# Eight-batch transformer block with layer norm, attention and quantised gated feed-forward

A Trainium2 kernel in raw Bass, and a series of changes to it. Each change is traced through the code, then its result is given.

For each of eight batches the tensor engine's `tok` multiplies four image tiles into PSUM banks 0 to 3, and the scalar engine's `copy_h` moves them into `h_all`, whose fifth tile per batch is loaded text. The vector engine normalises each batch into `xn`, the tensor engine transposes it into banks 4 to 7, `split_x` stores the high half in `X`, and `low_x` stores the low half. Attention then runs in slots through two `work` buffers, guarded by `work_full` and `work_free`; a second normalisation and a quantised feed-forward follow. Each engine runs its own instruction stream, and semaphore counts alone order the engines against each other. Some counts are seeded: `act.sem_inc(h_copied, 4)` marks banks 0 to 3 as free for the first batch.

## The inputs

The reference program's inputs, by name, type and shape:

~~~text
x: float32 [8, 512, 256, 4]
txt: float32 [8, 128, 256]
L0_tok_weight: float32 [256, 4]
L0_tok_weighted_sum: float32 [256, 256]
L0_attn_W_Q: float32 [16, 64, 256]
L0_attn_b_Q: float32 [16, 64]
L0_attn_W_K: float32 [16, 64, 256]
L0_attn_b_K: float32 [16, 64]
L0_attn_W_V: float32 [16, 64, 256]
L0_attn_b_V: float32 [16, 64]
L0_attn_W_O: float32 [16, 256, 64]
L0_attn_b_O: float32 [256]
L0_ffn_w_gate: float32 [768, 256]
L0_ffn_w_up: float32 [768, 256]
L0_ffn_w_down: float32 [256, 768]
~~~

## The kernel

This version passes the check below. Parts that the changes do not touch are left out, as marked.

~~~python
import concourse.bass as bass
from concourse import mybir
from contextlib import ExitStack
F32, F16, I16, U16 = mybir.dt.float32, mybir.dt.float16, mybir.dt.int16, mybir.dt.uint16
I32, U32 = mybir.dt.int32, mybir.dt.uint32
ALU = mybir.AluOpType
ACT = mybir.ActivationFunctionType
AX = mybir.AxisListType
RMAX = bass.bass_isa.ReduceOp.max
B = 8
T_IMG, T_TXT = 512, 128
T = T_IMG + T_TXT
TT = T // 128
HT = T // 2
D = 256
KT = D // 128
DC = 4
HEADS, DH = 16, 64
HD = HEADS * DH
PAIRS = HEADS // 2
F = 768
FT = F // 128
BLK = 32
NBLK = FT * D // BLK
LN_EPS = 1e-5
QMAX16, QMAX4 = 32767.0, 7.0
W_SCALE = 8.0
M_UNIT = 32768.0
RING = 4
LEAD = 4
UNITS = B * FT
GC = 1024
NG = FT * B * T // GC
DT = 4
ND = B * TT // DT
class Ready:
    def __init__(self, eng, sem, base=0):
        self.eng, self.sem, self.base, self.n = eng, sem, base, 0
    def __call__(self, ins, wait=True):
        self.n += 1
        ins.then_inc(self.sem, 1)
        if wait:
            self.eng.wait_ge(self.sem, self.base + self.n)
def build(nc, xT, txt, ws, wb, wq, wk, wv, wo, bq, bk, bv, bo, w_up, w_gate, w_down, out):
    ctx = ExitStack()
    with ctx:
        sem = lambda name: ctx.enter_context(nc.semaphore(name))
        start = 16512
        end = 229344
        at = [start]
        def place(name, shape, dt, where=None):
            where = at if where is None else where
            n = mybir.dt.size(dt)
# ... lines 54 to 88 left out
        XB = 2 * KT * T
        x_at = at[0]
        X = place("X", [128, B * XB], F16)
# ... lines 92 to 131 left out
        G = place("G", [128, FT, B * T], F32, a)
# ... lines 133 to 151 left out
        ps = ctx.enter_context(nc.psum_tensor("ps", [128, 8, 512], F32))
# ... lines 153 to 156 left out
        h_dram = nc.dram_tensor("h_scratch", [B, TT, 128, D], F32, kind="Internal").ap()
        u_dram = nc.dram_tensor("u_scratch", [128, FT * B * T], F32, kind="Internal").ap()
        S_SCORE, S_OUT, S_X, S_XI, S_U, S_UM, S_G, S_GM, S_T, S_TM, S_O, S_OM, S_Y, S_TMP, S_RED, S_ALL = (
# ... lines 160 to 191 left out
        def n_prob(S, u, h):
            return 20 * (S + 1) + 2 * u + h + 1
        def n_av(S, u):
            return 10 * (S + 1) + u + 1
        def n_sum(S, u, h=1):
            half, j = divmod(u, TT)
            return 16 * (S + 1) + half * 8 + (max(j, 1) - 1) * 2 + h + 1
        def back(S, u, n):
            return (S, u - n) if u >= n else (S - 1, u - n + 10)
        START = [("Q", 0, 0), ("K", 0, 1)] + [("max", k, (1 + k) % 2) for k in range(10)] + [("row", 0, 1), ("Q", 1, 0)]
        TAIL = [("inv", 0, 1), ("sum", 0, 0), ("inv", 1, 0), ("O", 0, 1), ("O", 1, 0), ("O", 2, 1), ("O", 3, 0), ("O", 4, 1),
                ("L", 0, 0), ("L", 1, 1), ("L", 2, 0), ("L", 3, 1), ("L", 4, 0)]
        def counted(order, x, upto=None):
            n = 0
            for name, k, y in order:
                n += x == y
                if (name, k) == upto:
                    break
            return n
        def finishing(s):
            return min(s, 2) if isinstance(s, int) else 2
        def slot_base(x, b, s, last=False):
            per_slot = 8 if x == 0 else 7
            short = (3 if x == 0 else 0)
            per_batch = 8 * per_slot - short + counted(TAIL, x)
            skipped = (0 if s < 7 else (1 - x if s == 7 else 7)) if last else 0
            before = (0, 6)[s] if x == 0 and isinstance(s, int) and s < 2 else per_slot * s - short
            return counted(START, x) + per_batch * b + before - skipped
        def n_work(b, s, use, i=0, last=False):
            x0, x1 = slot_base(0, b, s, last), slot_base(1, b, s, last)
            if use == "sum":
# ... lines 223 to 231 left out
            return 1, x1 + 1
        def n_tail(b, last, use, i):
            x = {(name, k): y for name, k, y in TAIL}[use, i]
            return x, slot_base(x, b, 8, last) + counted(TAIL, x, (use, i))
        def n_start(use, i=0):
            x = {(name, k): y for name, k, y in START}[use, i]
            return x, counted(START, x, (use, i))
        TAIL_AFTER_SUM = counted(TAIL, 0) - counted(TAIL, 0, ("sum", 0))
# ... lines 240 to 250 left out
        def _(sp):
            sp.dma_start(ws_sb[:, :, :], ws.rearrange("(k p) o -> p k o", p=128)).then_inc(ws_loaded, 16)
            sp.dma_start(wb_sb[:, :, :], wb.rearrange("d o -> (d o)").unsqueeze(0).to_broadcast([128, DC * D]).rearrange("p (d o) -> p d o", d=DC)
                         ).then_inc(wb_loaded, 16)
            for i in range(4):
                sp.dma_start(xbuf[i][:, :, :, :], xT[0, i]).then_inc(x_loaded[i], 16)
            with sp.Fori(1, B) as b:
                for i in range(4):
                    sp.wait_ge(tok_done, 4 * (b - 1) + i + 1)
                    sp.dma_start(xbuf[i][:, :, :, :], xT[bass.ds(b, 1), i].rearrange("a p k d t -> (a p) k d t")
                                 ).then_inc(x_loaded[i], 16)
            sp.wait_ge(h_stored, 16 * B)
            sp.wait_ge(work_full[0], 1)
            with sp.Fori(0, B) as b:
                sp.wait_ge(h2_stored, 16 * b)
                sp.dma_start(h2[:, :, :], h_dram[bass.ds(b, 1)].rearrange("a j p d -> p (a j) d")).then_inc(h_loaded, 16)
                sp.wait_ge(xn2_ready, TT * (b + 1))
                sp.dma_start(h_dram[bass.ds(b, 1)].rearrange("a j p d -> p (a j) d"), h2[:, :, :]).then_inc(h2_stored, 16)
            with sp.Fori(0, B) as b:
                for f in range(FT):
                    sp.wait_ge(unit_copied, 3 + UNITS + FT * b + f + 1)
                    sp.dma_start(u_dram[:, bass.ds(b * T + f * B * T, T)], ubuf[f % 3][:, :]
                                 ).then_inc(u_stored[f % 3], 16)
            for k in range(3):
                sp.wait_ge(u_stored[k], 16 * 2 * B)
            sp.wait_ge(unit_done, 2 * UNITS)
            for k in range(2):
                sp.dma_start(uin[k][:, :], u_dram[:, k * GC:(k + 1) * GC]).then_inc(u_loaded[k], 16)
            with sp.Fori(1, NG // 2) as c:
                for k in range(2):
                    sp.wait_ge(uq_ready, 2 * (c - 1) + k + 1)
                    sp.dma_start(uin[k][:, :], u_dram[:, bass.ds(c * 2 * GC + k * GC, GC)]).then_inc(u_loaded[k], 16)
            hd = h_dram.rearrange("b j p d -> (b j) p d")
            sp.wait_ge(scales_ready, 3)
            sp.wait_ge(h2_stored, 16 * B)
            with sp.Fori(0, ND // 2) as c:
                for k in range(2):
                    sp.wait_ge(y_ready, DT * (2 * c + k))
                    sp.dma_start(hin[k][:, :, :], hd[bass.ds(c * 2 * DT + k * DT, DT)].rearrange("j p d -> p j d")
                                 ).then_inc(hin_loaded[k], 16)
        @block.gpsimd
        def _(pool):
            pool.memset(ident[:, :], 0.0).then_inc(const_ready, 1)
            pool.memset(ident16[:, :], 0.0).then_inc(const_ready, 1)
            pool.wait_ge(const_ready, 2)
            for m in (ident, ident16):
                pool.affine_select(out=m[:, :], in_=m[:, :], compare_op=ALU.not_equal, fill=1.0, base=0,
                                   pattern=[[-1, 128]], channel_multiplier=1).then_inc(ident_ready, 1)
            pool.wait_ge(amax_ready, 1)
            pool.partition_all_reduce(amax_all[:, 0:7], amax[:, 0:7], 128, RMAX).then_inc(amax_reduced, 1)
            bo_b = bo_row[:, :].unsqueeze(1).to_broadcast([128, TT, D])
            pool.wait_ge(bias_loaded, 96)
            with pool.Fori(0, B) as b:
                pool.wait_ge(xn_ready, TT * (b + 1))
                hb = h_all[:, bass.ds(b * TT, TT), :]
                pool.tensor_tensor(hb, hb, bo_b, ALU.add).then_inc(bo_added, 1)
                pool.wait_ge(bo_added, b + 1)
                pool.dma_start(h_dram[bass.ds(b, 1)].rearrange("a j p d -> p (a j) d"), hb).then_inc(h_stored, 16)
            pool.wait_ge(h_stored, 16 * B)
            pool.wait_ge(work_full[0], 1)
            pool.sem_inc(sum_done, 16)
            def pool_slot(b, s, par, last):
                S = 8 * b + s
                for half in range(2):
                    for j in range(1, TT):
                        for h in range(2):
                            u = half * TT + j
                            dst = psum_p[:, h, half * HT:(half + 1) * HT]
                            pool.wait_ge(prob_ready, n_prob(S, u, h))
                            if j == 1:
                                if half == 0 and h == 0:
                                    if isinstance(s, int) and s == 0:
                                        pool.wait_ge(work_full[0], slot_base(0, b, 0) - TAIL_AFTER_SUM)
                                    else:
                                        pool.wait_ge(work_full[0], n_work(b, s, "sum", last=last)[1])
                                src = probs[:, (10 * par + u - 1) % RING, h, :]
                            else:
                                pool.wait_ge(sum_done, n_sum(S, u - 1, h))
                                src = dst
                            pool.tensor_tensor(dst, src, probs[:, (10 * par + u) % RING, h, :], ALU.add).then_inc(sum_done, 1)
            pool_slot.eng = pool
            with pool.Fori(0, B - 1) as b:
                slots(pool_slot, b, False)
            slots(pool_slot, B - 1, True)
            def all_max(k):
                width = 2 if k == 2 else 1
                pool.wait_ge(red_ready, k + 1)
                pool.partition_all_reduce(sc[:, 18 + 2 * k:18 + 2 * k + width], sc[:, 30:30 + width], 128, RMAX).then_inc(red_done, 1)
            all_max(0)
            all_max(1)
            with pool.Fori(0, UNITS // 2) as c:
                for k in range(2):
                    n = 2 * c + k
                    pool.wait_ge(sg_ready, n + 1)
                    pool.wait_ge(p_ready, n + 1)
                    pool.sem_inc(sq_start, 1)
                    pool.tensor_scalar(sq[k][:, :], sg[k][:, :], 65536.0, 1.0, ALU.mult, ALU.mult).then_inc(sq_ready, 1)
            all_max(2)
            all_max(3)
        @block.tensor
        def _(pe):
            mm = nc.tensor.matmul
            def tok(b, i):
                pe.wait_ge(x_loaded[i], 16 * (b + 1))
                pe.wait_ge(h_copied, 4 * b + i + 1)
                for n in range(KT * DC):
                    k, d = divmod(n, DC)
                    last = mm(ps[:, i, 0:D], xbuf[i][:, k, d, :], w2[:, k, d, :], start=n == 0, stop=n == KT * DC - 1)
                last.then_inc(tok_done, 1)
            def xn_transposes(b):
                for i in range(TT):
                    pe.wait_ge(xn_ready, TT * b + i + 1)
                    pe.wait_ge(x_lo_ready, TT * b + (1 if i == 4 else 0))
                    for k in range(KT):
                        last = nc.tensor.transpose(ps[:, 4 + i % 4, k * 128:(k + 1) * 128], xn[:, i, k * 128:(k + 1) * 128], ident[:, :])
                    last.then_inc(xt_done, 1)
            pe.wait_ge(w2_ready, KT)
            with pe.Fori(0, LEAD - 1) as b:
                for i in range(4):
                    tok(b, i)
            pe.wait_ge(ident_ready, 2)
            for w in range(3):
# ... lines 373 to 377 left out
                        pe.wait_ge(ffn_lo_ready, 2 * (n - 1))
                    for m in range(6):
                        if w < 2:
                            src = ffn_raw[w][:, m * D + g * 128:m * D + (g + 1) * 128]
                            dst = ps[:, bank + m // 3, (m % 3) * 128:(m % 3 + 1) * 128]
                        else:
                            dt_, f = divmod(m, 3)
                            src = ffn_raw[w][:, dt_ * F + (3 * g + f) * 128:dt_ * F + (3 * g + f + 1) * 128]
                            dst = ps[:, bank + dt_, f * 128:(f + 1) * 128]
                        last = nc.tensor.transpose(dst, src, ident[:, :])
                    last.then_inc(ffn_t_done, 1)
            for i in range(4):
                tok(LEAD - 1, i)
            pe.wait_ge(ffn_lo_ready, 12)
            with pe.Fori(0, B - LEAD) as c:
                for k in range(2):
                    tok(c + LEAD, 2 * k)
                    tok(c + LEAD, 2 * k + 1)
                    xn_transposes(2 * c + k)
            def use(where, fill):
                x, n = where
                pe.wait_ge(work_free[x], n - 1)
                fill(work[x]).then_inc(work_full[x], 1)
            def project(wi, bb, pair):
                def fill(w):
                    n = 0
                    for k in range(KT):
                        for wt, xs in ((w_hi[wi], (0, 1)), (w_lo[wi], (0,))):
                            lhsT = wt[:, k, bass.ds(pair * 128, 128)]
                            for xp in xs:
                                for half in range(2):
                                    last = mm(w[:, half, 0:HT], lhsT, X[:, bass.ds(bb * XB + (xp * KT + k) * T + half * HT, HT)],
                                              start=n < 2, stop=n >= 10)
                                    n += 1
                    return last
# ... lines 413 to 439 left out
            def sum_rows(w):
                for i in range(4):
                    h, half = divmod(i, 2)
                    last = mm(w[32 * i:32 * i + 32, 0, 0:HT], ones[:, :], psum_p[:, h, half * HT:(half + 1) * HT], start=True, stop=True)
                return last
            def spread_inv(w):
                for half in range(2):
                    for h in range(2):
                        row = 32 * (2 * h + half)
                        last = mm(w[64 * h:64 * h + 64, half, 0:HT], ident[:, row:row + 1].to_broadcast([128, DH]), inv[:, :], start=True, stop=True)
                return last
# ... lines 451 to 459 left out
            def xn2_tile(j):
                def fill(w):
                    for k in range(KT):
                        last = nc.tensor.transpose(w[:, 0, k * 128:(k + 1) * 128], xn2[:, j, k * 128:(k + 1) * 128], ident[:, :])
                    return last
                return fill
# ... lines 466 to 475 left out
            def pe_slot(b, s, par, last):
                S = 8 * b + s
# ... lines 478 to 481 left out
                def maximum_of(i):
                    if nxt and 0 <= i < 10:
                        use(n_work(b, s, "max", i, last), max_tile(other, i))
                if finish:
                    pe.wait_ge(work_free[1], n_work(b, s - 1, "row", last=last)[1])
                else:
                    pe.wait_ge(v_copied, TT * (b + 1))
                for u in range(10):
                    half, j = divmod(u, TT)
                    for h in range(2):
                        pe.wait_ge(prob_ready, n_prob(*back(S, u, 1), h))
                        mm(score[h], kA[par][:, h, j * 128:(j + 1) * 128], qA[par][:, h, half * HT:(half + 1) * HT], start=True, stop=False)
                        mm(score[h], kB[par][0:65, h, j * 128:(j + 1) * 128], qB[par][0:65, h, half * HT:(half + 1) * HT],
                           start=False, stop=True).then_inc(score_ready, 1)
                    if u == 0 and nxt:
                        use(n_work(b, s, "K", last=last), project(1, b + (s + 1) // 8, (s + 1) % 8))
# ... lines 498 to 556 left out
            use(n_start("Q", 1), project(0, 0, 1))
            pe.wait_ge(work_free[1], n_start("row")[1])
            with pe.Fori(0, B - 1) as b:
                slots(pe_slot, b, False)
# ... lines 561 to 564 left out
            for x, k in ((0, 4), (1, 3)):
                pe.wait_ge(work_free[x], n_tail(B - 1, True, "L", k)[1])
            for w in (1, 0):
                with pe.Fori(0, B) as b:
# ... lines 569 to 583 left out
            pe.wait_ge(unit_copied, 3 + 2 * UNITS)
            with pe.Fori(0, ND // 2) as c:
                for k in range(2):
                    n = 2 * c + k
                    pe.wait_ge(ol_ready, n + 1)
                    for j in range(DT):
                        pe.wait_ge(y_ready, DT * n)
                        m = 0
                        for f in range(FT):
                            for ot, wt in ((oh, ffn_hi[2]), (oh, ffn_lo[2]), (ol, ffn_hi[2])):
                                last = mm(ps[:, 4 * k + j, 0:D], ot[k][:, f, j * 128:(j + 1) * 128], wt[:, f * D:(f + 1) * D],
                                          start=m == 0, stop=m == 3 * FT - 1)
                                m += 1
                        last.then_inc(y_done, 1)
        @block.scalar
        def _(act):
            fn = nc.scalar.activation
            act.sem_inc(h_copied, 4)
            for i, w in enumerate((wq, wk, wv)):
                act.dma_start(w_raw[i][:, :].rearrange("p (k n) -> p k n", k=KT), w.rearrange("(k p) n -> p k n", p=128)).then_inc(attn_w_loaded, 16)
            act.dma_start(w_raw[3][:, :].rearrange("p (k n) -> p k n", k=PAIRS), wo.rearrange("(k p) n -> p k n", p=128)).then_inc(wo_loaded, 16)
            for i, bias in enumerate((bq, bk, bv)):
                act.dma_start(b_raw[:, i, :], bias).then_inc(bias_loaded, 16)
                if i < 2:
                    act.dma_start(b_second[:, i, :], bias[64:128, :]).then_inc(bias_loaded, 16)
            act.dma_start(bo_row[:, :], bo.unsqueeze(0).to_broadcast([128, D])).then_inc(bias_loaded, 16)
            for i, w in enumerate((w_up, w_gate, w_down)):
                act.dma_start(ffn_raw[i][:, :].rearrange("p (k n) -> p k n", k=(FT, FT, KT)[i]), w.rearrange("(k p) n -> p k n", p=128)).then_inc(ffn_w_loaded, 16)
            for b in range(B):
                act.dma_start(h_all[:, b * TT + TT - 1, :], txt[b]).then_inc(txt_loaded, 16)
            def copy_h(b, tiles=range(4)):
                for i in tiles:
                    act.wait_ge(tok_done, 4 * b + i + 1)
                    fn(h_all[:, bass.ds(b * TT + i, 1), :].rearrange("p a d -> p (a d)"), ps[:, i, 0:D], ACT.Copy).then_inc(h_copied, 1)
            def split_x(b):
                for i in range(TT):
                    act.wait_ge(xt_done, TT * b + i + 1)
                    dst = X[:, bass.ds(b * XB, KT * T)].rearrange("p (k t) -> p k t", k=KT)[:, :, i * 128:(i + 1) * 128]
                    fn(dst, ps[:, 4 + i % 4, 0:D].rearrange("p (k t) -> p k t", k=KT), ACT.Copy).then_inc(x_hi_ready, 1)
            with act.Fori(0, LEAD - 2) as b:
                copy_h(b)
            act.wait_ge(wmul_ready, 1)
            for i in range(4):
                dst = w_hi[i][:, :, :].rearrange("p k n -> p (k n)") if i < 3 else wo_hi[:, :, :].rearrange("p k n -> p (k n)")
                fn(dst, w_raw[i][:, :], ACT.Copy, scale=wmul[:, i:i + 1]).then_inc(w_hi_ready, 1)
            copy_h(LEAD - 2)
            for w in range(3):
                for g in range(2):
                    n = 2 * w + g
                    bank = 4 + 2 * (n % 2)
                    act.wait_ge(ffn_t_done, n + 1)
                    for m in range(2):
                        if w < 2:
                            dst = ffn_hi[w][:, g * F + m * 384:g * F + (m + 1) * 384]
                            src = ps[:, bank + m, 0:384]
                        else:
                            dst = ffn_hi[w][:, :].rearrange("p (f n) -> p f n", n=D)[:, 3 * g:3 * g + 3, m * 128:(m + 1) * 128]
                            src = ps[:, bank + m, 0:384].rearrange("p (f n) -> p f n", n=128)
                        fn(dst, src, ACT.Copy, scale=wmul[:, 4 + w:5 + w]).then_inc(ffn_hi_ready, 1)
            copy_h(LEAD - 1)
            act.wait_ge(w_lo_ready, 4)
            with act.Fori(0, B - LEAD) as c:
                for k in range(2):
                    copy_h(c + LEAD, (2 * k, 2 * k + 1))
                    split_x(2 * c + k)
            act.wait_ge(x_lo_ready, TT * B)
            act.sem_inc(prob_ready, 20)
            def hi_part(dst, wi, sem_hi, where, P, pair, par):
                x, n = where
                act.wait_ge(work_full[x], n)
                for h in range(2):
                    fn(dst[par][0:64, h, :].rearrange("p (a n) -> p a n", a=2), work[x][64 * h:64 * h + 64, :, 0:HT], ACT.Identity,
                       bias=b_scaled[64 * h:64 * h + 64, wi, bass.ds(pair, 1)]).then_inc(sem_hi, 1)
            def move_rows(where, par):
                x, n = where
                act.wait_ge(work_full[x], n)
                for h in range(2):
                    flat = work[x].rearrange("p a n -> p (a n)")
                    ins = fn(qB[par][64:65, h, :], flat[64 + 32 * h:65 + 32 * h, 0:T], ACT.Copy)
                    ins.then_inc(work_free[x] if h else row_chain, 1)
            def copy_v(bb, j):
                act.wait_ge(v_projected, TT * bb + j + 1)
                fn(v_all[:, j, :], v_bank[j % 2].rearrange("p a n -> p (a n)"), ACT.Copy).then_inc(v_copied, 1)
            def o_high(b, pair, where):
                x, n = where
                act.wait_ge(work_free[x], n)
                act.wait_ge(work_full[1], slot_base(1, b, 0) - 2)
                fn(o_hi[:, bass.ds(pair, 1), :].rearrange("p a t -> p (a t)"), o_norm[:, :], ACT.Identity,
                   bias=b_scaled[:, 2, bass.ds(pair, 1)]).then_inc(o_hi_ready, 1)
            def copy_sums(S, where):
                x, n = where
                act.wait_ge(inverted, S)
                act.wait_ge(work_full[x], n)
                fn(sums[:, :], work[x][:, 0, 0:HT], ACT.Copy).then_inc(work_free[x], 1)
            def save_output(S, par):
                act.wait_ge(av_done, n_av(S, 9))
                fn(o_raw[par][:, :].rearrange("p (a n) -> p a n", a=2), av, ACT.Copy).then_inc(av_saved, 1)
            def stage_v(S, pair, par):
                act.wait_ge(av_done, 10 * S)
                act.wait_ge(v_copied, TT * (S // 8 + 1))
                fn(v_pair[par][:, :, :], v_all[:, :, bass.ds(pair * 128, 128)], ACT.Copy).then_inc(v_staged, 1)
            def act_slot(b, s, par, last):
                S = 8 * b + s
# ... lines 687 to 710 left out
            def act_tail(b, last):
# ... lines 712 to 724 left out
                for i in range(TT):
                    x, n = n_tail(b, last, "L", i)
                    act.wait_ge(work_full[x], n)
                    dst = X32[:, bass.ds(b * (XB // 2), KT * T)].rearrange("p (k t) -> p k t", k=KT)[:, :, i * 128:(i + 1) * 128]
                    fn(dst, work[x][:, 0, 0:D].rearrange("p (k t) -> p k t", k=KT), ACT.Copy).then_inc(work_free[x], 1)
            hi_part(qA, 0, q_hi_ready, n_start("Q", 0), 0, 0, 0)
            hi_part(kA, 1, k_hi_ready, n_start("K", 0), 0, 0, 0)
# ... lines 732 to 742 left out
            def copy_unit(n, f, dst):
                act.wait_ge(unit_done, n + 1)
                fn(dst.rearrange("p (a n) -> p a n", a=2), ps[:, 2 * (f % 3):2 * (f % 3) + 2, 0:HT], ACT.Copy).then_inc(unit_copied, 1)
# ... lines 746 to 779 left out
        def _(dve):
# ... lines 781 to 784 left out
            for k in range(KT):
                v.tensor_tensor(w2[:, k, :, :], ws_sb[:, k, :].unsqueeze(1).to_broadcast([128, DC, D]), wb_sb[:, :, :], ALU.mult).then_inc(w2_ready, 1)
            step(v.memset(ones[:, :], 1.0), wait=False)
            dve.wait_ge(attn_w_loaded, 48)
            for i in range(3):
                step(v.tensor_reduce(amax[:, i:i + 1], w_raw[i][:, :], op=ALU.max, axis=AX.X, apply_absolute_value=True), wait=False)
            dve.wait_ge(wo_loaded, 16)
            step(v.tensor_reduce(amax[:, 3:4], w_raw[3][:, :], op=ALU.max, axis=AX.X, apply_absolute_value=True), wait=False)
            dve.wait_ge(bias_loaded, 96)
            step(v.tensor_reduce(bmax[:, :], b_raw[:, :, :], op=ALU.max, axis=AX.X, apply_absolute_value=True), wait=False)
            dve.wait_ge(ffn_w_loaded, 48)
            for i in range(3):
                step(v.tensor_reduce(blk_max[:, i, :], ffn_raw[i][:, :].rearrange("p (n c) -> p n c", c=BLK), op=ALU.max, axis=AX.X,
                                     apply_absolute_value=True), wait=i == 2)
            step(v.tensor_reduce(amax[:, 4:7], blk_max[:, :, :], op=ALU.max, axis=AX.X))
            v.scalar_tensor_tensor(amax[:, 0:3], bmax[:, :], 1.0 / 16, amax[:, 0:3], ALU.mult, ALU.max).then_inc(amax_ready, 1)
# ... lines 801 to 803 left out
            step(v.reciprocal(wmul[:, 0:7], pow2[:, 0:7]))
            v.tensor_scalar(wmul[:, 0:7], wmul[:, 0:7], W_SCALE, None, ALU.mult).then_inc(wmul_ready, 1)
            dve.wait_ge(wmul_ready, 1)
            for i in range(3):
                step(v.tensor_scalar(b_scaled[:, i, :], b_raw[:, i, :], wmul[:, i:i + 1], None, ALU.mult), wait=False)
            for i in range(2):
                step(v.tensor_scalar(b_second[:, i, :], b_second[:, i, :], wmul[0:64, i:i + 1], None, ALU.mult), wait=False)
            step(v.scalar_tensor_tensor(S_SCORE, pow2[:, 0:1], 1.0 / (W_SCALE * W_SCALE * DH ** 0.5), pow2[:, 1:2], ALU.mult, ALU.mult), wait=False)
            step(v.scalar_tensor_tensor(S_OUT, pow2[:, 2:3], 1.0 / (W_SCALE * W_SCALE), pow2[:, 3:4], ALU.mult, ALU.mult))
            step(v.tensor_scalar(blk_s[:, :, :], blk_max[:, :, :], 1.0 / QMAX4, 1e-12, ALU.mult, ALU.max))
# ... lines 814 to 821 left out
            for i in range(4):
                dve.wait_ge(w_hi_ready, i + 1)
                hi = w_hi[i][:, :, :].rearrange("p k n -> p (k n)") if i < 3 else wo_hi[:, :, :].rearrange("p k n -> p (k n)")
                lo = w_lo[i][:, :, :].rearrange("p k n -> p (k n)") if i < 3 else wo_lo[:, :, :].rearrange("p k n -> p (k n)")
                v.scalar_tensor_tensor(lo, w_raw[i][:, :], wmul[:, i:i + 1], hi, ALU.mult, ALU.subtract).then_inc(w_lo_ready, 1)
            for w in range(3):
                for g in range(2):
                    n = 2 * w + g
                    bank = 4 + 2 * (n % 2)
                    for m in range(2):
                        dve.wait_ge(ffn_hi_ready, 2 * n + m + 1)
                        if w < 2:
                            view = lambda t: t[:, g * F + m * 384:g * F + (m + 1) * 384]
                            src = ps[:, bank + m, 0:384]
                        else:
                            view = lambda t: t[:, :].rearrange("p (f n) -> p f n", n=D)[:, 3 * g:3 * g + 3, m * 128:(m + 1) * 128]
                            src = ps[:, bank + m, 0:384].rearrange("p (f n) -> p f n", n=128)
                        v.scalar_tensor_tensor(view(ffn_lo[w]), src, wmul[:, 4 + w:5 + w], view(ffn_hi[w]), ALU.mult, ALU.subtract).then_inc(ffn_lo_ready, 1)
            NORM = 2 + 3 + 4 + 3 + 3
            def row_stats(n, last_moments, between=lambda: None):
                link = Ready(dve, norm_chain, NORM * n)
                link(last_moments, wait=False)
                between()
                dve.wait_ge(norm_chain, NORM * n + 1)
                v.memset(rs[:, 2, :], 0.0)
                for j in range(TT):
                    ins = v.bn_aggr(bn2[:, j, :], bn6[:, j, :])
                link(ins)
                y, vh, t, u = (rs[:, i, :] for i in range(4))
                var = bn2[:, :, 1]
                link(v.tensor_scalar(u, var, LN_EPS, None, ALU.add))
                link(v.tensor_scalar(t.bitcast(U32), u.bitcast(U32), 1, None, ALU.logical_shift_right))
                v.tensor_scalar(vh, u, 0.5, None, ALU.mult)
                link(v.tensor_scalar(y.bitcast(I32), t.bitcast(I32), -1.0, 1597463007.0, ALU.mult, ALU.add))
                link(v.tensor_tensor(t, y, y, ALU.mult))
                link(v.tensor_tensor(t, t, vh, ALU.mult))
                link(v.tensor_scalar(t, t, -1.0, 1.5, ALU.mult, ALU.add))
                link(v.tensor_tensor(y, y, t, ALU.mult))
                for _ in range(2):
                    link(v.tensor_tensor(t, y, y, ALU.mult))
                    link(v.tensor_tensor(t, t, vh, ALU.mult))
                    link(v.scalar_tensor_tensor(y, t, 1.5, y, ALU.subtract, ALU.mult))
                assert link.n == NORM
            def normalise(dst, src, ready):
                for j in range(TT):
                    v.tensor_scalar(dst[:, j, :], src(j), bn2[:, j, 0:1], rs[:, 0, j:j + 1], ALU.subtract, ALU.mult).then_inc(ready, 1)
            h_tile = lambda b, j: h_all[:, bass.ds(b * TT + j, 1), :].rearrange("p a d -> p (a d)")
            def stats1(b, between=lambda: None):
                dve.wait_ge(h_copied, 4 * (b + 2))
                dve.wait_ge(xn_ready, TT * b)
                for j in range(TT):
                    ins = v.bn_stats(bn6[:, j, :], h_tile(b, j))
                row_stats(b, ins, between)
            def normalise1(b):
                dve.wait_ge(xt_done, TT * b)
                normalise(xn, lambda j: h_tile(b, j), xn_ready)
            def low_x(b):
                part = lambda hl, j: X[:, bass.ds(b * XB + hl * KT * T, KT * T)].rearrange("p (k t) -> p k t", k=KT)[:, :, j * 128:(j + 1) * 128]
                for j in range(TT):
                    dve.wait_ge(x_hi_ready, TT * b + j + 1)
                    v.tensor_tensor(part(1, j), ps[:, 4 + j % 4, 0:D].rearrange("p (k t) -> p k t", k=KT), part(0, j), ALU.subtract).then_inc(x_lo_ready, 1)
            dve.wait_ge(txt_loaded, 16 * B)
            stats1(0)
            with dve.Fori(0, B - 2) as b:
                normalise1(b)
                stats1(b + 1, between=lambda: low_x(b))
            normalise1(B - 2)
            low_x(B - 2)
            stats1(B - 1)
            normalise1(B - 1)
            low_x(B - 1)
            dve.wait_ge(x_lo_ready, TT * B)
            dve.wait_ge(xn_ready, TT * B)
            for par in range(2):
                v.memset(kB[par][64:65, :, :], M_UNIT).then_inc(unit_ready, 1)
            def low_part(Pq, where, wi, par, pair):
                x, n = where
                hi, sem_hi = ((qA, q_hi_ready), (kA, k_hi_ready))[wi]
                dst, rows = ((qA, slice(64, 128)), (kB, slice(0, 64)))[wi]
                for h in range(2):
                    bias = b_second if h else b_scaled
                    dve.wait_ge(sem_hi, 2 * Pq + h + 1)
                    ins = v.scalar_tensor_tensor(dst[par][rows, h, :].rearrange("p (a n) -> p a n", a=2), work[x][64 * h:64 * h + 64, :, 0:HT],
                                                 bias[0:64, wi, bass.ds(pair, 1)],
                                                 hi[par][0:64, h, :].rearrange("p (a n) -> p a n", a=2), ALU.add, ALU.subtract)
                    ins.then_inc(work_free[x] if h else prep_chain, 1)
                if wi == 0:
                    v.tensor_copy(qB[par][0:64, :, :], qA[par][0:64, :, :]).then_inc(prep_chain, 1)
                else:
                    v.tensor_copy(kA[par][64:128, :, :], kA[par][0:64, :, :]).then_inc(qk_ready, 1)
            def low_parts(Pq, where_q, where_k, par, pair):
                low_part(Pq, where_q, 0, par, pair)
                low_part(Pq, where_k, 1, par, pair)
            def maximum(where, i):
                x, n = where
                dve.wait_ge(work_full[x], n)
                v.tensor_reduce(nmax[:, i:i + 1], work[x][:, :, 0:HT], op=ALU.max, axis=AX.XY, negate=True).then_inc(work_free[x], 1)
            def to_unit(last_where):
                x, n = last_where
                dve.wait_ge(work_free[x], n)
                v.tensor_scalar(nmax16[:, :], nmax[:, :], 1.0 / M_UNIT, None, ALU.mult).then_inc(nmax_ready, 1)
            def invert_sums(where):
                x, n = where
                dve.wait_ge(work_free[x], n)
                v.reciprocal(inv[:, :], sums[:, :]).then_inc(inverted, 1)
            def scale_output(b, pair, par, where):
                x, n = where
                dve.wait_ge(work_full[x], n)
                dve.wait_ge(av_saved, 8 * b + pair + 1)
                dve.wait_ge(o_lo_ready, 8 * b + pair)
                two = lambda t: t.rearrange("p (a n) -> p a n", a=2)
                v.tensor_tensor(two(o_norm[:, :]), two(o_raw[par][:, :]), work[x][:, :, 0:HT], ALU.mult).then_inc(work_free[x], 1)
            def o_low(b, pair):
                dve.wait_ge(o_hi_ready, 8 * b + pair + 1)
                one = lambda t: t[:, bass.ds(pair, 1), :].rearrange("p a t -> p (a t)")
                v.scalar_tensor_tensor(one(o_lo), o_norm[:, :], b_scaled[:, 2, bass.ds(pair, 1)], one(o_hi), ALU.add, ALU.subtract).then_inc(o_lo_ready, 1)
            def dve_slot(b, s, par, last):
                S = 8 * b + s
# ... lines 940 to 953 left out
                    to_unit(n_work(b, s, "max", 9, last))
                else:
                    o_low(b, s - 2)
                if not zero:
                    invert_sums(n_work(b, s, "sum", last=last))
            dve_slot.eng = dve
            def dve_tail(b, last):
                if not last:
                    low_part(8 * b + 9, n_work(b, 7, "Q"), 0, 1, 1)
                scale_output(b, 6, 0, n_tail(b, last, "inv", 0))
                o_low(b, 6)
                invert_sums(n_tail(b, last, "sum", 0))
                scale_output(b, 7, 1, n_tail(b, last, "inv", 1))
                o_low(b, 7)
                dve.wait_ge(h_loaded, 16 * (b + 1))
                def moments(i):
                    x, n = n_tail(b, last, "O", i)
                    dve.wait_ge(work_free[x], n)
                    return v.bn_stats(bn6[:, i, :], h2[:, i, :])
                for i in range(TT):
                    x, n = n_tail(b, last, "O", i)
                    dve.wait_ge(work_full[x], n)
                    v.scalar_tensor_tensor(h2[:, i, :], work[x][:, 0, 0:D], S_OUT, h2[:, i, :], ALU.mult, ALU.add).then_inc(work_free[x], 1)
                    if i:
                        moments(i - 1)
                row_stats(B + b, moments(TT - 1))
                dve.wait_ge(work_full[0], slot_base(0, b, 0))
                normalise(xn2, lambda j: h2[:, j, :], xn2_ready)
                dve.wait_ge(xn2_ready, TT * (b + 1))
                v.tensor_reduce(xmax[:, bass.ds(b, 1)], xn2[:, :, :], op=ALU.max, axis=AX.XY, apply_absolute_value=True).then_inc(x2_max, 1)
            low_parts(0, n_start("Q", 0), n_start("K", 0), 0, 0)
            for i in range(10):
                maximum(n_start("max", i), i)
            to_unit(n_start("max", 9))
            low_part(1, n_start("Q", 1), 0, 1, 1)
            dve.wait_ge(h_stored, 16 * B)
            with dve.Fori(0, B - 1) as b:
                slots(dve_slot, b, False)
                dve_tail(b, False)
            slots(dve_slot, B - 1, True)
            dve_tail(B - 1, True)
            scale_link = Ready(dve, scale_chain)
            def tensor_max(k, parts):
                for n, p in enumerate(parts):
                    ins = v.tensor_reduce(sc[:, 30 + n:31 + n], p, op=ALU.max, axis=AX.X)
                    if n < len(parts) - 1:
                        scale_link(ins, wait=False)
                ins.then_inc(red_ready, 1)
                dve.wait_ge(red_done, k + 1)
                return [sc[:, 18 + 2 * k + n:19 + 2 * k + n] for n in range(len(parts))]
            def quant_scale(top, unit, scale, mult):
                scale_link(v.tensor_scalar(S_TMP, top, unit, 1.0 / QMAX16, ALU.mult, ALU.mult))
                scale_link(v.tensor_scalar(scale, S_TMP, 1e-12, None, ALU.max))
                scale_link(v.reciprocal(S_ALL, scale))
                ins = v.tensor_scalar(mult, S_ALL, unit, None, ALU.mult)
                return ins
# ... lines 1010 to 1014 left out
            for x, k in ((0, 4), (1, 3)):
                dve.wait_ge(work_free[x], n_tail(B - 1, True, "L", k)[1])
            def quantise_x(b):
                dve.wait_ge(xl_ready, b)
                v.tensor_scalar(xq[:, :], X32[:, bass.ds(b * (XB // 2), KT * T)], S_XI, None, ALU.mult).then_inc(xq_chain, 1)
                dve.wait_ge(xq_chain, b + 1)
                part = lambda hl: X[:, bass.ds(b * XB + hl * KT * T, KT * T)]
                v.tensor_copy(part(0), xq[:, :]).then_inc(xh_ready, 1)
                dve.wait_ge(xh_ready, b + 1)
                v.tensor_tensor(part(1), xq[:, :], part(0), ALU.subtract).then_inc(xl_ready, 1)
            def gate_maxima(b, fs):
                for f in fs:
                    n = FT * b + f
                    dve.wait_ge(unit_copied, 3 + n + 1)
                    v.tensor_reduce(gmax[:, bass.ds(n, 1)], G[:, f, bass.ds(b * T, T)], op=ALU.max, axis=AX.X,
                                    apply_absolute_value=True).then_inc(g_max, 1)
# ... lines 1031 to 1075 left out
            def quantise_o(n, k):
                dve.wait_ge(ol_ready, n)
                dve.wait_ge(y_done, DT * n)
                v.tensor_scalar(oq[:, :, :], G[:, :, bass.ds(n * DT * 128, DT * 128)], S_OM, None, ALU.mult).then_inc(oq_ready, 1)
                dve.wait_ge(oq_ready, n + 1)
                v.tensor_copy(oh[k][:, :, :], oq[:, :, :]).then_inc(oh_ready, 1)
                dve.wait_ge(oh_ready, n + 1)
                v.tensor_tensor(ol[k][:, :, :], oq[:, :, :], oh[k][:, :, :], ALU.subtract).then_inc(ol_ready, 1)
            def results(n, c, k):
                dve.wait_ge(hin_loaded[k], 16 * (c + 1))
                dve.wait_ge(out_stored[k], 16 * c)
                for j in range(DT):
                    dve.wait_ge(y_done, DT * (n + 1) + j + 1)
                    v.scalar_tensor_tensor(yout[k][:, j, :], ps[:, 4 * k + j, 0:D], S_Y, hin[k][:, j, :], ALU.mult, ALU.add).then_inc(y_ready, 1)
            dve.sem_inc(y_ready, DT)
            quantise_o(0, 0)
# ... lines 1092 to 1098 left out
def kernel(**inputs):
# ... lines 1100 to 1123 left out
    args = [nc.dram_tensor(k, v.shape, mybir.dt.from_np(v.dtype), kind="ExternalInput").ap() for k, v in arrays.items()]
    out = nc.dram_tensor("out", (B, T, D), F32, kind="ExternalOutput").ap()
# ... lines 1126 to 1129 left out
~~~

## The check

Each version is built for the chip and then run in the instruction-level simulator with its race detector on. The run must end, and the outputs must be finite and agree with the reference within bounds. A version can fail by a data race (a PSUM bank conflict among them), a semaphore race, a deadlock, NaN or inf, wrong values, a read of memory that it has not written, or a refusal by the build. The simulator fills memory that was never written with NaN and refuses most reads of bytes that still belong to an earlier tile.

## Change 1, to the kernel above

~~~diff
--- before.py
+++ after.py
@@ -598,7 +598,6 @@
         @block.scalar
         def _(act):
             fn = nc.scalar.activation
-            act.sem_inc(h_copied, 4)
             for i, w in enumerate((wq, wk, wv)):
                 act.dma_start(w_raw[i][:, :].rearrange("p (k n) -> p k n", k=KT), w.rearrange("(k p) n -> p k n", p=128)).then_inc(attn_w_loaded, 16)
             act.dma_start(w_raw[3][:, :].rearrange("p (k n) -> p k n", k=PAIRS), wo.rearrange("(k p) n -> p k n", p=128)).then_inc(wo_loaded, 16)
@@ -620,6 +619,7 @@
                     act.wait_ge(xt_done, TT * b + i + 1)
                     dst = X[:, bass.ds(b * XB, KT * T)].rearrange("p (k t) -> p k t", k=KT)[:, :, i * 128:(i + 1) * 128]
                     fn(dst, ps[:, 4 + i % 4, 0:D].rearrange("p (k t) -> p k t", k=KT), ACT.Copy).then_inc(x_hi_ready, 1)
+            act.sem_inc(h_copied, 4)
             with act.Fori(0, LEAD - 2) as b:
                 copy_h(b)
             act.wait_ge(wmul_ready, 1)
@@ -837,10 +837,12 @@
                             view = lambda t: t[:, :].rearrange("p (f n) -> p f n", n=D)[:, 3 * g:3 * g + 3, m * 128:(m + 1) * 128]
                             src = ps[:, bank + m, 0:384].rearrange("p (f n) -> p f n", n=128)
                         v.scalar_tensor_tensor(view(ffn_lo[w]), src, wmul[:, 4 + w:5 + w], view(ffn_hi[w]), ALU.mult, ALU.subtract).then_inc(ffn_lo_ready, 1)
-            NORM = 2 + 3 + 4 + 3 + 3
-            def row_stats(n, last_moments, between=lambda: None):
+            NORM = 2 + 3 + 12
+            def row_stats(n, tile, between=lambda: None):
                 link = Ready(dve, norm_chain, NORM * n)
-                link(last_moments, wait=False)
+                for j in range(TT):
+                    ins = v.bn_stats(bn6[:, j, :], tile(j))
+                link(ins, wait=False)
                 between()
                 dve.wait_ge(norm_chain, NORM * n + 1)
                 v.memset(rs[:, 2, :], 0.0)
@@ -853,14 +855,11 @@
                 link(v.tensor_scalar(t.bitcast(U32), u.bitcast(U32), 1, None, ALU.logical_shift_right))
                 v.tensor_scalar(vh, u, 0.5, None, ALU.mult)
                 link(v.tensor_scalar(y.bitcast(I32), t.bitcast(I32), -1.0, 1597463007.0, ALU.mult, ALU.add))
-                link(v.tensor_tensor(t, y, y, ALU.mult))
-                link(v.tensor_tensor(t, t, vh, ALU.mult))
-                link(v.tensor_scalar(t, t, -1.0, 1.5, ALU.mult, ALU.add))
-                link(v.tensor_tensor(y, y, t, ALU.mult))
-                for _ in range(2):
+                for _ in range(3):
                     link(v.tensor_tensor(t, y, y, ALU.mult))
                     link(v.tensor_tensor(t, t, vh, ALU.mult))
-                    link(v.scalar_tensor_tensor(y, t, 1.5, y, ALU.subtract, ALU.mult))
+                    link(v.tensor_scalar(t, t, -1.0, 1.5, ALU.mult, ALU.add))
+                    link(v.tensor_tensor(y, y, t, ALU.mult))
                 assert link.n == NORM
             def normalise(dst, src, ready):
                 for j in range(TT):
@@ -869,9 +868,7 @@
             def stats1(b, between=lambda: None):
                 dve.wait_ge(h_copied, 4 * (b + 2))
                 dve.wait_ge(xn_ready, TT * b)
-                for j in range(TT):
-                    ins = v.bn_stats(bn6[:, j, :], h_tile(b, j))
-                row_stats(b, ins, between)
+                row_stats(b, lambda j: h_tile(b, j), between)
             def normalise1(b):
                 dve.wait_ge(xt_done, TT * b)
                 normalise(xn, lambda j: h_tile(b, j), xn_ready)
@@ -966,17 +963,13 @@
                 scale_output(b, 7, 1, n_tail(b, last, "inv", 1))
                 o_low(b, 7)
                 dve.wait_ge(h_loaded, 16 * (b + 1))
-                def moments(i):
-                    x, n = n_tail(b, last, "O", i)
-                    dve.wait_ge(work_free[x], n)
-                    return v.bn_stats(bn6[:, i, :], h2[:, i, :])
                 for i in range(TT):
                     x, n = n_tail(b, last, "O", i)
                     dve.wait_ge(work_full[x], n)
                     v.scalar_tensor_tensor(h2[:, i, :], work[x][:, 0, 0:D], S_OUT, h2[:, i, :], ALU.mult, ALU.add).then_inc(work_free[x], 1)
-                    if i:
-                        moments(i - 1)
-                row_stats(B + b, moments(TT - 1))
+                x, n = n_tail(b, last, "O", TT - 1)
+                dve.wait_ge(work_free[x], n)
+                row_stats(B + b, lambda j: h2[:, j, :])
                 dve.wait_ge(work_full[0], slot_base(0, b, 0))
                 normalise(xn2, lambda j: h2[:, j, :], xn2_ready)
                 dve.wait_ge(xn2_ready, TT * (b + 1))
~~~

The change moves `act.sem_inc(h_copied, 4)` below the scalar engine's DMA issues, moves the `bn_stats` calls into `row_stats`, and writes all three Newton steps in one form. Two things are to be checked: whether the single `work_free` wait on the last "O" tile covers all five `h2` writes that `bn_stats` reads, and whether the `norm_chain` links per `row_stats` call number exactly `NORM`.

`n_tail(b, last, "O", TT - 1)` finds `("O", 4, 1)`, the fourth entry of `TAIL` on buffer 1, so the wait is `work_free[1]` at `slot_base(1, b, 8, last) + 4`. `use` fills a buffer for the n-th time only at n - 1 frees, and the vector engine reads it only at `work_full[x]` n, so this count comes from the write of `h2[:, 4, :]` itself. Writes 0 to 3 stand ahead of it on the same queue. The Trainium skill's page "VectorE: DVE Perf Modes" says a semaphore or one intervening vector op removes a stale same-engine read. The semaphore wait is on the write of tile 4, and it covers the writes of tiles 0 to 3 ahead of it on the same queue as well, so all five are covered.

The links are one on the last `bn_stats`, one on the last `bn_aggr`, three for `u`, `t` and `y`, and 3 x 4 in the Newton loop. That is 17, equal to `2 + 3 + 12`, so call n starts at 17n; `low_x` in `between()` adds only to `x_lo_ready`.

The moved seed follows DMA issues that await nothing and precedes the first `copy_h`, so `tok(0, i)` still finds its counts 1 to 4.

Verdict: it passes the check.

Result: the version passed the check.

## Change 2, on top of change 1

~~~diff
--- before.py
+++ after.py
@@ -643,8 +643,8 @@
             copy_h(LEAD - 1)
             act.wait_ge(w_lo_ready, 4)
             with act.Fori(0, B - LEAD) as c:
+                copy_h(c + LEAD)
                 for k in range(2):
-                    copy_h(c + LEAD, (2 * k, 2 * k + 1))
                     split_x(2 * c + k)
             act.wait_ge(x_lo_ready, TT * B)
             act.sem_inc(prob_ready, 20)
~~~

The change makes the scalar engine copy all four tiles of batch `c + LEAD` before its two `split_x` calls, leaving the tensor engine's order as it was. Two things are to be checked: whether `h_copied` still reaches each count that `tok` and `stats1` await, and whether `tok_done` for tiles 2 and 3 can arrive before `split_x(2 * c)` has run.

Before the scalar engine's loop, `h_copied` gets the seed of 4 and sixteen copies, 20 in all. In trip c = 0 `tok(4, i)` awaits `4 * b + i + 1`, which is 17 to 20, and `stats1(1)` awaits 12. These counts are all there, so `h_copied` holds nobody back.

The tensor engine's trip c = 0 issues tiles 0 and 1 of batch 4, which takes `tok_done` from 16 to 18, then `xn_transposes(0)`, and only then tiles 2 and 3. The scalar engine now goes through all of `copy_h(4)` first. It copies tiles 0 and 1 and then awaits `tok_done` at 4 x 4 + 2 + 1 = 19.

`xn_transposes(0)` puts tiles 0 to 3 into banks 4 to 7. Tile 4 returns to bank 4 and awaits `x_lo_ready` 1. That increment is the first of `low_x(0)`, which the vector engine runs as `between` in `stats1(1)` and which awaits `x_hi_ready` 1. Only `split_x(0)` gives that, and it is queued behind `copy_h(4)`. Scalar waits for tensor, tensor for vector, vector for scalar: a deadlock.

Verdict: it deadlocks.

Result: the version deadlocked.

~~~text
DeadlockException: Deadlock detected!
simulate(): machine quiescent with 9 timeline(s) still parked — deadlock:
  Core 0: PE waits for DVE, DVE waits for ACT, ACT waits for PE.
  The program has branches, so an instruction said to be still to come may never run.
  Core 0: PE is stuck at I-1757 (Matmult, kernel.py:365): x_lo_ready (Sem119) is 0 and must be >= 1. DVE I-8850 (TensorTensor, kernel.py:879) would add 1, but comes 1 instruction after I-11056, where DVE is stuck; 14 more instructions would add to it.
  Core 0: DVE is stuck at I-11056 (FusedRegOps, just before kernel.py:879): x_hi_ready (Sem118) is 0 and must be >= 1. ACT I-6091 (Activation, kernel.py:621) would add 1, but comes 7 instructions after I-10924, where ACT is stuck; 9 more instructions would add to it.
[cut]
~~~

## Change 3, on top of change 1

~~~diff
--- before.py
+++ after.py
@@ -879,12 +879,9 @@
                     v.tensor_tensor(part(1, j), ps[:, 4 + j % 4, 0:D].rearrange("p (k t) -> p k t", k=KT), part(0, j), ALU.subtract).then_inc(x_lo_ready, 1)
             dve.wait_ge(txt_loaded, 16 * B)
             stats1(0)
-            with dve.Fori(0, B - 2) as b:
+            with dve.Fori(0, B - 1) as b:
                 normalise1(b)
                 stats1(b + 1, between=lambda: low_x(b))
-            normalise1(B - 2)
-            low_x(B - 2)
-            stats1(B - 1)
             normalise1(B - 1)
             low_x(B - 1)
             dve.wait_ge(x_lo_ready, TT * B)
~~~

The change extends the vector engine's loop to `B - 1` iterations, so that `low_x(B - 2)` runs inside `stats1(B - 1)` instead of before it. Two things are to be checked: whether the `h_copied` count awaited by `stats1(B - 1)` is reachable before `low_x(B - 2)` has run, and whether `norm_chain` keeps its expected count across `between()`.

`stats1(7)`, called in the new trip b = 6, awaits `h_copied` at 4 x 9 = 36: the seed of 4 and all 32 copies. In its last trip, c = 3, the scalar engine runs `copy_h` for tiles 0 and 1 of batch 7, which brings the count to 4 + 28 + 2 = 34. Then comes `split_x(6)`, and tiles 2 and 3 follow only after that.

`split_x(6)` needs `xt_done` 31 to 35. The tensor engine transposes tiles 0 to 3 of batch 6 into banks 4 to 7, reaching 34. Tile 4 goes to bank 4 again and awaits `x_lo_ready` at 5 x 6 + 1 = 31. `low_x(5)` left that count at 30, and the next increment belongs to `low_x(6)`. That call is now the `between` of `stats1(7)`, behind the wait for 36. The vector engine waits for the scalar engine's copies, the scalar engine for the fifth transpose, and the tensor engine for the vector engine.

`norm_chain` would keep its count, since `low_x` adds only to `x_lo_ready`. The vector engine never gets as far as that link in call 7, and the block deadlocks.

Verdict: it deadlocks.

Result: the version deadlocked.

~~~text
DeadlockException: Deadlock detected!
simulate(): machine quiescent with 9 timeline(s) still parked — deadlock:
  Core 0: DVE waits for ACT, ACT waits for PE, PE waits for DVE.
  The program has branches, so an instruction said to be still to come may never run.
  Core 0: DVE is stuck at I-10988 (FusedRegOps, just before kernel.py:844): h_copied (Sem115) is 34 and must be >= 36. ACT I-6041 (Activation, kernel.py:616) adds 1 on each pass of its loop, and ACT is stuck in that loop at I-10867; 3 more instructions would add to it.
  Core 0: ACT is stuck at I-10867 (FusedRegOps, just before kernel.py:621): xt_done (Sem117) is 34 and must be >= 35. PE I-1734 (Matmult, kernel.py:365) adds 1 on each pass of its loop, and PE is stuck in that loop at I-1757; 9 more instructions would add to it.
[cut]
~~~

## Change 4, to the kernel above

~~~diff
--- before.py
+++ after.py
@@ -598,7 +598,6 @@
         @block.scalar
         def _(act):
             fn = nc.scalar.activation
-            act.sem_inc(h_copied, 4)
             for i, w in enumerate((wq, wk, wv)):
                 act.dma_start(w_raw[i][:, :].rearrange("p (k n) -> p k n", k=KT), w.rearrange("(k p) n -> p k n", p=128)).then_inc(attn_w_loaded, 16)
             act.dma_start(w_raw[3][:, :].rearrange("p (k n) -> p k n", k=PAIRS), wo.rearrange("(k p) n -> p k n", p=128)).then_inc(wo_loaded, 16)
~~~

The change removes the scalar engine's `act.sem_inc(h_copied, 4)`, leaving the increments in `copy_h` and every wait on `h_copied` as they were. Two things are to be checked: whether the threshold `4 * (b + 2)` in `stats1` matches the copies that `copy_h` has counted by then, and whether the `h_copied` wait in `tok` can be met for the first batch.

`copy_h` adds one per copied tile, so without the seed `h_copied` stands at 4(b + 1) once batch b is copied. `stats1(b)` awaits `4 * (b + 2)`, so it would be held for the copies of the following batch, and `stats1(7)` awaits 36 where eight batches give only 32. That is a fault in itself, but it is not met first. Ahead of `stats1(0)` the vector engine stands at `dve.wait_ge(w_hi_ready, i + 1)`, and the scalar engine gives `w_hi_ready` only after its loop of `copy_h` over batches 0 and 1.

`tok(0, 0)` finds `x_loaded[0]` at 16, because the sync engine issues the first four loads of `xT` without awaiting any other engine's progress. It then awaits `h_copied` at 4 x 0 + 0 + 1 = 1, ahead of its first `mm`. The count starts at 0, and its first increment is on the copy of tile 0 of batch 0. That copy awaits `tok_done` 1, which `last.then_inc(tok_done, 1)` gives at the end of the same `tok(0, 0)`. The tensor engine waits for the scalar engine's first copy, and the scalar engine waits for the tensor engine's first product. Neither can start, and the block deadlocks.

Verdict: it deadlocks.

Result: the version deadlocked.

~~~text
DeadlockException: Deadlock detected!
simulate(): machine quiescent with 49 timeline(s) still parked — deadlock:
  core 0 I-10752: parked on SemWait { wait: SyncWait { sync_type: semaphore, id: 114, ant_name: Some("tok_done"), wait_mode: sem_ge_reg, wait_value: None, wait_reg: Some("SP_tmp_175") }, receive_overhead_ns: 0 }
  core 0 I-10774: parked on SemWait { wait: SyncWait { sync_type: semaphore, id: 116, ant_name: Some("xn_ready"), wait_mode: sem_ge_reg, wait_value: None, wait_reg: Some("Pool_tmp_376") }, receive_overhead_ns: 8 }
  core 0 I-10896: parked on SemWait { wait: SyncWait { sync_type: semaphore, id: 114, ant_name: Some("tok_done"), wait_mode: sem_ge_reg, wait_value: None, wait_reg: Some("Activation_tmp_5930") }, receive_overhead_ns: 4 }
[cut]
~~~
